# A change to a kernel

A Trainium2 kernel in raw Bass for eight cores. Each change is traced through the code before it is run; then its result is given, and at the end why.

## The inputs

From the reference program:

~~~python
kernel_name = 'mk_conv_seq_d1_conv_nchw192_8aa788'
_drawn_inputs = setup_inputs
def setup_inputs(seed: int = 0):
    np.random.seed(seed)
    _w = jnp.asarray
    def _rec_inputs():
        import jax
        import jax.numpy as jnp
        _gk = jax.random.key(seed)
        x = -0.0001538 + 1 * jax.random.normal(jax.random.fold_in(_gk, 1), (8, 192, 64, 64), jnp.float32)
        return x
    x = _rec_inputs()
    def _L0_conv_setup():
        import jax, jax.numpy as jnp
        import numpy as np
        LATENT = 96
        RDK = LATENT ** 0.5
        key = jax.random.key(seed)
        k1, k2, k3, k4, k5 = jax.random.split(key, 5)
        B, C, H, W = (8, 192, 64, 64)
        x = jax.random.normal(k1, (B, C, H, W), dtype=jnp.float32)
        Wt = jax.random.normal(k2, (3 * LATENT, C), dtype=jnp.float32) * 0.05
        bt = jax.random.normal(k3, (3 * LATENT,), dtype=jnp.float32) * 0.05
        Wd = jax.random.normal(k4, (C, LATENT), dtype=jnp.float32) * 0.05
        bd = jax.random.normal(k5, (C,), dtype=jnp.float32) * 0.05
        return {'x': x, 'Wt': Wt, 'bt': bt, 'Wd': Wd, 'bd': bd}
    _L0_conv_all = _L0_conv_setup()
    _L0_conv_in = {k: v for k, v in _L0_conv_all.items() if k in ('Wt', 'bt', 'Wd', 'bd', )}
    del _L0_conv_all
    return {
        "x": x,
        "L0_conv_Wt": _L0_conv_in["Wt"],
        "L0_conv_bt": _L0_conv_in["bt"],
        "L0_conv_Wd": _L0_conv_in["Wd"],
        "L0_conv_bd": _L0_conv_in["bd"],
    }
def setup_inputs(seed=0):
    import zlib
    import numpy as np
    out = dict(_drawn_inputs(seed))
    spreads = {}
    factors = {'L0_conv_Wt': 4.226}
    for name, (base, spread) in spreads.items():
        noise = np.random.default_rng([zlib.crc32(name.encode()), seed]).standard_normal(out[name].shape)
        drawn = base * np.exp(spread * noise) if base else spread * noise
        out[name] = jnp.asarray(drawn.astype(out[name].dtype))
    for name, factor in factors.items():
        out[name] = (out[name] * factor).astype(out[name].dtype)
    return out
~~~

## The kernel

This version passes the check below. Parts that the changes do not touch are left out, as marked.

~~~python
from contextlib import ExitStack
import numpy as np
import concourse.bass as bass
import concourse.mybir as mybir
from concourse.bass_utils import run_bass_kernel_spmd
F32 = mybir.dt.float32
F32R = mybir.dt.float32r
F16 = mybir.dt.float16
I32 = mybir.dt.int32
ALU = mybir.AluOpType
ACT = mybir.ActivationFunctionType
AX = mybir.AxisListType
P = 128
CHUNK = 512
def attention_conv_kernel(nc, x, x_parts, w_parts, wd, identity, out):
    C, N = x.shape
    L = wd.shape[0] - 1
    W3 = 3 * L
    R = C - P
    BIAS_LO = R + 32
    RB = BIAS_LO + 1
    HALVES = 2
    CH = C // HALVES
    CHUNKS = N // CHUNK
    QT = N // P
    KT = CHUNK // P
    MAXES = KT * CHUNKS
    V2 = 2 * L + 1
    ACC_STRIDE = CHUNK // 2
    HALF = CHUNK // 2
    END_ORDER = (1, 0)
    SCALE = float(L) ** -0.5
    P_SCALE_LOG = 10
    P_SHIFT = P_SCALE_LOG * float(np.log(2.0))
    C_LOG = int(np.ceil(np.log2(C)))
    QK_TOP_LOG = 11
    V_TOP_LOG = 14
    ROW_LOG = 15
    LS = L + 2
    LEAST = 2.0 ** -40
    EXPONENT_BITS = 0x7F800000
    KINDS = "qvk"
    WARM = 12
    WARM_BETWEEN = 6
    S_RING = 3
    FOUR = 4
    LO_AHEAD = 2
    M_RING = 2
    P_RING = 6
    LAG = 2
    IN_SECOND = (0, P - L - 2)
    IN_FIRST = (IN_SECOND[1], IN_SECOND[1] + P - L)
    THIRD = (IN_FIRST[1], L)
    THIRD_ROWS = THIRD[1] - THIRD[0]
    FIRST_QBS = (0, 2, 4, CHUNKS)
    FIRST = len(FIRST_QBS) - 1
    PASSES = [(0, KT * a, KT * b) for a, b in zip(FIRST_QBS, FIRST_QBS[1:])] + [(c, 0, QT) for c in range(1, CHUNKS)]
    LAST_PASS = len(PASSES) - 1
    BASE = [sum(end - first for _, first, end in PASSES[:p]) for p in range(len(PASSES) + 1)]
    TILES = BASE[-1]
    MAX_BASE = [b for b in BASE]
    PASS_OF = [p for p, (_, first, end) in enumerate(PASSES) for _ in range(first, end)]
    QK = [(name[0], int(name[1:])) for name in "k0 q0 q1 q2 q3 q4 q5 q6 q7 k1 k2 k5 k6 k7 k3 k4".split()]
    FROM_PSUM = 3
    RAW = [(name[0], int(name[1:])) for name in "v0 v1 q2 v2 q3 v3 q4 v4 q5 v5 k1 k2 q6 v6 q7 v7 k3 k4".split()]
    RAW_BANK = "m0 m1 a0 m0 a1 m1 a0 m0 a1 m1 a0 a1 a0 a1 a0 a1 a0 a1".split()
    TILES_MADE = [(name[0], int(name[1:])) for name in "k0 q0 q1 k5 k6 k7".split()]
    TILE_BANK = {"k0": "s0", "q0": "s1", "q1": "s2"}
    BY_BANK = [[u for u, name in enumerate(RAW_BANK) if name == of] for of in ("m0", "m1", "a0", "a1")]
    RAW_HEIR = {u: users[n - 1] for users in BY_BANK for n, u in enumerate(users) if n}
    Y_USES = [(name[0], int(name[1:])) for name in "v0 v1 v2 v3 v4 v5 v6 v7 f0 k5 k6 k7".split()]
    Y_AT = {(0, 2): ("v", 2), (0, 6): ("v", 3), (1, 1): ("v", 4), (1, 5): ("v", 5), (2, 1): ("v", 6), (2, 5): ("v", 7),
            (2, 9): ("k", 5), (2, 11): ("k", 6), (2, 13): ("k", 7)}
    FACTOR_AT = (2, 7)
    WD_AT = (3, 13)
    RAW_HI_AT = {(0, 0): ("q", 5), (0, 2): ("q", 6), (0, 4): ("q", 7), (0, 6): ("k", 1), (2, 7): ("k", 2),
                 (3, 9): ("k", 3), (3, 17): ("k", 4)}
    RAW_COPY_AT = {(0, 7): ("q", 4), (1, 2): ("q", 5), (1, 4): ("q", 6), (1, 6): ("q", 7), (2, 3): ("k", 1),
                   (2, 8): ("k", 2), (3, 10): ("k", 3), (3, 18): ("k", 4)}
    FIRST_RATES = (3, 5, 6, 6)
    EARLY_MAXES = 4
    AHEAD = 2
    MAX_AT = [{} for _ in PASSES]
    early = [(p, n) for p in range(1, FIRST) for n in range(BASE[p + 1] - BASE[p])] + [(FIRST, n) for n in range(MAXES)]
    early = early[EARLY_MAXES:]
    early_pairs = [(p, r) for p in range(FIRST) for r in range(0, BASE[p + 1] - BASE[p], 2)][:-AHEAD]
    for pair, rate in enumerate(FIRST_RATES):
        MAX_AT[0][2 * pair] = early[:rate]
        early = early[rate:]
    early_pairs = early_pairs[BASE[1] // 2:]
    for i, (p, r) in enumerate(early_pairs):
        MAX_AT[p][r] = early[i * len(early) // len(early_pairs):(i + 1) * len(early) // len(early_pairs)]
    end = BASE[FIRST] - BASE[FIRST - 1]
    for i in range(AHEAD):
        MAX_AT[FIRST - 1][end - 2 * AHEAD + 2 * i] = [(FIRST + 1, 2 * i), (FIRST + 1, 2 * i + 1)]
    FOURS = QT // FOUR
    def maxima_of_four(p, b):
        of, n = (p + 1, FOUR * (b + 1)) if b < FOURS - 1 else (p + 2, 0)
        return [(of, n + i) for i in range(FOUR)] if of <= LAST_PASS else []
    TURN_FOUR = 3
    PROJECT_FOURS = (4, 5)
    M_USES = [("max", n) for n in range(MAX_BASE[FIRST + 1] + FOUR)]
    for p in range(FIRST, LAST_PASS + 1):
        for b in range(FOURS):
            maxima = [("max", MAX_BASE[of] + n) for of, n in maxima_of_four(p, b)]
            M_USES += maxima[:-1]
            if b == TURN_FOUR and p < LAST_PASS:
                M_USES.append(("turn", p - FIRST))
            if b in PROJECT_FOURS and p < LAST_PASS:
                M_USES.append(("project", HALVES * (p - FIRST) + PROJECT_FOURS.index(b)))
            M_USES += maxima[-1:]
    M_USE_AT = {use: u for u, use in enumerate(M_USES)}
    def maxima_at(p, r):
        due = MAX_AT[p].get(r - r % 2, ())
        half = (len(due) + 3) // 2
        return due[r % 2:r % 2 + 1], due[2:half] if r % 2 == 0 else due[max(half, 2):]
    POOL_LO = list(range(BASE[1]))
    POOL_LO += [g for g in range(BASE[FIRST], TILES - 1) if (g - BASE[FIRST]) % FOUR == FOUR - 1]
    y_view = out.rearrange("(h c) n -> c h n", h=HALVES)
    x_view = x.rearrange("(h c) n -> c h n", h=HALVES)
    ctx = ExitStack()
    with ctx:
        def sb(name, shape, dt=F32):
            return ctx.enter_context(nc.sbuf_tensor(name, shape, dt))
        def bank(name):
            return ctx.enter_context(nc.psum_tensor(name, [P, CHUNK], F32))
        def sem(name):
            return ctx.enter_context(nc.semaphore(name))
        x_stage = sb("x_stage", [P, CHUNKS, 2, CHUNK])
        x_hi = sb("x_hi", [P, CHUNKS, 2, CHUNK], F32R)
        x_lo = sb("x_lo", [P, CHUNKS, 2, CHUNK], F32R)
        w_in = sb("w_in", [P, 3, W3])
        wd_in = sb("wd_in", [L + 1, C])
        wa_hi = sb("wa_hi", [P, W3], F32R)
        wa_lo = sb("wa_lo", [P, W3], F32R)
        wb_mix = sb("wb_mix", [P, W3], F32R)
        wb_bias = sb("wb_bias", [RB, W3], F32R)
        wd_hi = sb("wd_hi", [L + 1, C], F32R)
        wd_lo = sb("wd_lo", [L + 1, C], F32R)
        ident = sb("ident", [P, P])
        ones = sb("ones", [P, P])
        row_const = sb("row_const", [2, CHUNK], F16)
        x_part_max = sb("x_part_max", [P, CHUNKS])
        warm = sb("warm", [P, 1])
        stats = sb("stats", [P, P])
        stat_max = sb("stat_max", [P, 1])
        stat_diag = sb("stat_diag", [P, 3])
        stat_all = sb("stat_all", [P, 3])
        bound = sb("bound", [P, 1])
        inverse_bound = sb("inverse_bound", [P, 1])
        to_half = sb("to_half", [P, 1])
        v_to_half = sb("v_to_half", [P, 1])
        v_power = sb("v_power", [P, 1])
        s_scale = sb("s_scale", [P, 1])
        q_hi = sb("q_hi", [P, N], F16)
        q_lo = sb("q_lo", [P, N], F16)
        k_hi = sb("k_hi", [P, N + (FIRST - 1) * CHUNK], F16)
        k_lo = sb("k_lo", [P, N], F16)
        v_all = sb("v_all", [P, N])
        v_ops = sb("v_ops", [P, QT, V2 + 1], F16)
        v_copied = sb("v_copied", [P, KT, L])
        copied = sb("copied", [L, 3, CHUNK])
        part_max = sb("part_max", [P, KT, CHUNKS])
        neg_max = sb("neg_max", [P, KT])
        max_rows = sb("max_rows", [P, 2, KT], F16)
        minus_row = sb("minus_row", [LS, 1], F16)
        first_factor = sb("first_factor", [P, (FIRST - 1) * KT])
        acc_first = sb("acc_first", [P, FIRST - 1, KT, V2])
        p_hi = sb("p_hi", [P, P_RING, CHUNK], F16)
        p_lo = sb("p_lo", [P, P_RING, CHUNK], F16)
        acc_sb = sb("acc_sb", [P, KT, V2])
        inverse = sb("inverse", [P, KT])
        att = sb("att", [P, KT, L + 1])
        att_hi = sb("att_hi", [L + 1, CHUNK], F32R)
        att_lo = sb("att_lo", [L + 1, CHUNK], F32R)
        y_sb = x_stage[0:CH, CHUNKS - 2, :, :]
        q_third, k_third = (v_all[0:P // 2 + THIRD_ROWS, :].bitcast(F16)[:, half * N:(half + 1) * N] for half in range(2))
        p_full = x_stage[:, CHUNKS - 1, :, :]
        wa_in, wb_in, bias_in = (w_in[:, i, :] for i in range(3))
        s_bank = [bank(f"s_bank{i}") for i in range(S_RING)]
        acc_bank = [bank(f"acc_bank{i}") for i in range(2)]
        y_bank = bank("y_bank")
        m_bank = [bank(f"m_bank{i}") for i in range(M_RING)]
        by_name = {"s0": s_bank[0], "s1": s_bank[1], "s2": s_bank[2], "a0": acc_bank[0], "a1": acc_bank[1],
                   "m0": m_bank[0], "m1": m_bank[1]}
        later_s_bank = [s_bank[(BASE[FIRST] - S_RING + i) % S_RING] for i in range(S_RING)] + [y_bank]
        end_s_bank = m_bank
        end_turn_bank = [y_bank, m_bank[0]]
        end_y_bank = [s_bank[0:2], [s_bank[2], m_bank[1]]]
        wa_landed = sem("wa_landed")
        wb_landed = sem("wb_landed")
        bias_landed = sem("bias_landed")
        wd_landed = sem("wd_landed")
        ident_in = sem("ident_in")
        bias_rows = sem("bias_rows")
        x_ones_set = sem("x_ones_set")
        columns_set = sem("columns_set")
        w_hi_done = sem("w_hi_done")
        w_lo_done = sem("w_lo_done")
        x_in = [[sem(f"x_in{part}_{j}") for j in range(CHUNKS)] for part in range(2)]
        x_hi_done = sem("x_hi_done")
        xa_lo_done = sem("xa_lo_done")
        xb_lo_done = sem("xb_lo_done")
        x_max_done = sem("x_max_done")
        row_const_set = sem("row_const_set")
        q_rows_in = sem("q_rows_in")
        stat_done = sem("stat_done")
        stat_turned = sem("stat_turned")
        stat_spread = sem("stat_spread")
        scale_step = sem("scale_step")
        tile_made = sem("tile_made")
        raw_made = sem("raw_made")
        raw_out = sem("raw_out")
        tile_hi_done = sem("tile_hi_done")
        tile_lo_done = sem("tile_lo_done")
        tile_copied = sem("tile_copied")
        copy_lo_done = sem("copy_lo_done")
        v_turned = sem("v_turned")
        v_hi_done = sem("v_hi_done")
        v_copy_done = sem("v_copy_done")
        v_lo_done = sem("v_lo_done")
        wd_scaled = sem("wd_scaled")
        wd_hi_done = sem("wd_hi_done")
        wd_done = sem("wd_done")
        max_made = sem("max_made")
        max_taken = sem("max_taken")
        max_joined = sem("max_joined")
        max_rows_done = sem("max_rows_done")
        max_row_in = sem("max_row_in")
        keys_again = sem("keys_again")
        q_packed = sem("q_packed")
        k_packed = [sem(f"k_packed{c}") for c in range(CHUNKS)]
        factor_made = sem("factor_made")
        factor_done = sem("factor_done")
        first_joined = sem("first_joined")
        first_added = sem("first_added")
        s_made = sem("s_made")
        p_done = sem("p_done")
        p_lo_done = sem("p_lo_done")
        pool_lo_done = sem("pool_lo_done")
        pv_done = sem("pv_done")
        acc_out = [sem("acc_out0"), sem("acc_out1")]
        inverse_done = sem("inverse_done")
        acc_joined = sem("acc_joined")
        att_done = sem("att_done")
        att_turned = sem("att_turned")
        att_hi_done = sem("att_hi_done")
        att_lo_done = sem("att_lo_done")
# ... lines 249 to 265 left out
        HALVES_KNOWN = 7
        V_HALVES_KNOWN = 8
        S_SCALE_KNOWN = 9
        V_POWER_KNOWN = 10
        def half_cols(a):
            return slice(a * HALF, (a + 1) * HALF)
        def end_sums(s, c0, c1):
            return acc_bank[s // 2][:, (s % 2) * ACC_STRIDE + c0:(s % 2) * ACC_STRIDE + c1]
        def cols(j):
            return slice(j * CHUNK, (j + 1) * CHUNK)
        def pass_cols(p):
            return cols(p)
        def max_cols(p):
            return cols(0 if p < FIRST else p)
        def raw(kind, i):
            if kind == "v":
                return v_all[0:L, cols(i)]
            return x_stage[0:L, i - 2, 0, :] if kind == "q" else x_stage[0:L, i - 1, 1, :]
        def tile_bank(kind, i):
            name = f"{kind}{i}"
            if (kind, i) in RAW:
                return by_name[RAW_BANK[RAW.index((kind, i))]]
            return by_name[TILE_BANK[name]] if name in TILE_BANK else y_bank
        def wait_qk(eng, kind, i):
            u = QK.index((kind, i))
            if u < FROM_PSUM:
                eng.wait_ge(tile_lo_done, u + 1)
            else:
                eng.wait_ge(copy_lo_done, u - FROM_PSUM + 1)
        def s_of(g):
            if g >= BASE[LAST_PASS] and (g - BASE[LAST_PASS]) % (2 * FOUR) == 2 * FOUR - 1:
                return m_bank[1]
            return s_bank[g % S_RING] if g < BASE[FIRST] else later_s_bank[(g - BASE[FIRST]) % FOUR]
        def m_of(*use):
            return m_bank[M_USE_AT[use] % M_RING] if use in M_USE_AT else m_bank[0]
        def wait_m_free(eng, *use):
            if use not in M_USE_AT:
                eng.wait_ge(max_taken, MAXES * CHUNKS)
                eng.wait_ge(y_done, use[1] if use[0] == "project" else HALVES * use[1])
                return
            u = M_USE_AT[use]
            kind, n = M_USES[u - M_RING] if u >= M_RING else (None, 0)
# ... lines 308 to 313 left out
        def wait_later_s_free(eng, g):
            at = g - BASE[FIRST]
            of_last = g - BASE[LAST_PASS]
            if of_last == 2 * FOUR - 1:
                eng.wait_ge(max_taken, MAXES * CHUNKS)
                eng.wait_ge(y_done, HALVES * (CHUNKS - 2))
            elif of_last >= 2 * FOUR and of_last % FOUR == FOUR - 1:
                wait_s_free(eng, g - 2 * FOUR)
            elif at == FOUR - 1:
                eng.wait_ge(tile_copied, QK.index(("k", 7)) - FROM_PSUM + 1)
            else:
                wait_s_free(eng, g - (FOUR if at >= FOUR else S_RING))
        def wait_s_free(eng, g):
            if g in POOL_LO:
                eng.wait_ge(p_done, g + 1)
            else:
                eng.wait_ge(p_lo_done, g + 1 - sum(h <= g for h in POOL_LO))
        def wait_p_lo(eng, g):
            if g in POOL_LO:
                eng.wait_ge(pool_lo_done, POOL_LO.index(g) + 1)
            else:
                eng.wait_ge(p_lo_done, g + 1 - sum(h <= g for h in POOL_LO))
        def wait_y_free(eng, kind, i):
            at = Y_USES.index((kind, i))
            if at == 0:
                eng.wait_ge(scale_step, 3)
            elif Y_USES[at - 1][0] == "v":
                eng.wait_ge(v_copy_done, Y_USES[at - 1][1] + 1)
            elif Y_USES[at - 1][0] == "f":
                eng.wait_ge(factor_done, 1)
            else:
                eng.wait_ge(tile_copied, QK.index(Y_USES[at - 1]) - FROM_PSUM + 1)
        block = ctx.enter_context(nc.Block())
        @block.sync
        def _(sp):
            def load_x(j):
                for part in range(2):
                    sp.dma_start(x_stage[:, j, part, :], x_parts[:, part, cols(j)]).then_inc(x_in[part][j], 16)
            def move_max_rows(p):
                sp.wait_ge(max_rows_done, 2 * p + 2)
                for r in range(2):
                    rows = k_hi[L + r:L + r + 1, pass_cols(p)] if p < FIRST else k_lo[L + r:L + r + 1, cols(p - FIRST + 1)]
                    row = rows.rearrange("o (p t) -> o p t", t=KT)
                    sp.dma_start(row, max_rows[:, r, :]).then_inc(max_row_in, 16)
            def pack(hi, lo, third, hi_cols, at, landed):
                sp.dma_start(hi[L:P, hi_cols] if hi is k_hi else lo[L:P, at],
                             hi[IN_FIRST[0]:IN_FIRST[1], hi_cols]).then_inc(landed, 16)
                sp.dma_start(lo[LS:P, at] if hi is k_hi else hi[LS:P, at],
                             hi[IN_SECOND[0]:IN_SECOND[1], hi_cols]).then_inc(landed, 16)
                for half in range(2):
                    sp.dma_start(third[half * P // 2:half * P // 2 + THIRD_ROWS, at],
                                 hi[THIRD[0]:THIRD[1], hi_cols]).then_inc(landed, 16)
            def pack_q(half):
                sp.wait_ge(tile_hi_done, QK.index(("q", (half + 1) * CHUNKS // 2 - 1)) + 1)
                sp.wait_ge(v_turned, CHUNKS // 2)
                at = slice(half * N // 2, (half + 1) * N // 2)
                pack(q_hi, q_lo, q_third, at, at, q_packed)
            def pack_k(c):
                sp.wait_ge(tile_hi_done, QK.index(("k", c)) + 1)
                sp.wait_ge(v_turned, CHUNKS)
                pack(k_hi, k_lo, k_third, pass_cols(c + FIRST - 1), cols(c), k_packed[c])
            def load_x_res(c):
                if c >= 1:
                    sp.wait_ge(y_out, 16 * HALVES * c)
                else:
                    sp.wait_ge(xa_lo_done, CHUNKS - 1)
                    sp.wait_ge(xb_lo_done, CHUNKS - 1)
                    sp.wait_ge(x_max_done, CHUNKS - 1)
                sp.dma_start(y_sb[:, :, :], x_view[:, :, cols(c)]).then_inc(x_res_in, 16)
            def store_y(c):
                for h in range(HALVES):
                    sp.wait_ge(y_done, HALVES * c + h + 1)
                    sp.dma_start(y_view[:, h, cols(c)], y_sb[:, h, :]).then_inc(y_out, 16)
            sp.dma_start(w_in[:, 0, :], w_parts[:, 0, :]).then_inc(wa_landed, 16)
            for j in range(CHUNKS):
                load_x(j)
                if j == 2:
                    sp.dma_start(ident[:, :], identity).then_inc(ident_in, 16)
                if j == 4:
                    sp.wait_ge(row_const_set, 1)
                    rows = q_hi[L:LS, :].rearrange("r (j n) -> r j n", n=CHUNK)
                    sp.dma_start(rows, row_const[:, :].unsqueeze(1).broadcast_to([2, CHUNKS, CHUNK]))\
                        .then_inc(q_rows_in, 16)
            sp.dma_start(wd_in[:, :], wd).then_inc(wd_landed, 16)
            sp.wait_ge(tile_hi_done, 1)
            for p in range(1, FIRST):
                sp.dma_start(k_hi[0:L, pass_cols(p)], k_hi[0:L, pass_cols(0)]).then_inc(keys_again, 16)
            move_max_rows(0)
            load_x_res(0)
            for p in range(1, FIRST):
                move_max_rows(p)
                pack_q(p - 1)
            pack_k(1)
            for c in range(CHUNKS):
                if c + 1 < CHUNKS:
                    move_max_rows(c + FIRST)
                if c + 2 < CHUNKS:
                    pack_k(c + 2)
                if c >= 1:
                    store_y(c - 1)
                    load_x_res(c)
            for n, a in enumerate(END_ORDER):
                for h in range(HALVES):
                    sp.wait_ge(end_done, HALVES * n + h + 1)
                    at = slice((CHUNKS - 1) * CHUNK + a * HALF, (CHUNKS - 1) * CHUNK + (a + 1) * HALF)
                    sp.dma_start(y_view[:, h, at], y_sb[:, h, half_cols(a)]).then_inc(y_out, 16)
            sp.wait_ge(y_out, 16 * HALVES * (CHUNKS + 1))
        @block.gpsimd
        def _(pool):
            nc.gpsimd.memset(ones[:, :], 1.0).then_inc(columns_set, 1)
            nc.gpsimd.memset(stats[:, :], 0.0).then_inc(columns_set, 1)
            nc.gpsimd.memset(row_const[:, :], 2.0 ** ROW_LOG).then_inc(row_const_set, 1)
            pool.wait_ge(columns_set, 2)
            nc.gpsimd.memset(stats[:, 2:3], LEAST).then_inc(columns_set, 1)
            pool.wait_ge(columns_set, 3)
            nc.gpsimd.memset(x_lo[R:RB, :, 1, :].bitcast(F32), 1.0).then_inc(x_ones_set, 1)
            pool.wait_ge(x_ones_set, 1)
            nc.gpsimd.memset(v_ops[:, :, L:L + 1], 1.0).then_inc(columns_set, 1)
            pool.wait_ge(columns_set, 4)
            nc.gpsimd.memset(minus_row[L:LS, :], -2.0 ** ROW_LOG).then_inc(columns_set, 1)
            pool.wait_ge(columns_set, 5)
            for j in range(CHUNKS):
                pool.wait_ge(x_hi_done, 2 * j + 1)
                if j >= 1:
                    pool.wait_ge(xb_lo_done, j + 1)
                nc.gpsimd.tensor_tensor(x_lo[:, j, 0, :], x_stage[:, j, 0, :], x_hi[:, j, 0, :], ALU.subtract)\
                    .then_inc(xa_lo_done, 1)
            pool.wait_ge(xa_lo_done, CHUNKS)
            def copy_lo(kind, i):
                n = QK.index((kind, i)) - FROM_PSUM
                hi, lo = (q_hi, q_lo) if kind == "q" else (k_hi, k_lo)
                at = max_cols(i + FIRST - 1) if kind == "k" else cols(i)
                src = raw(kind, i) if (kind, i) in RAW else copied[:, i - 5, :]
                pool.wait_ge(tile_copied, n + 1)
                nc.gpsimd.tensor_tensor(lo[0:L, cols(i)], src, hi[0:L, at], ALU.subtract)\
                    .then_inc(copy_lo_done, 1)
            def copied_v_lo(i):
                tiles = slice(i * KT, (i + 1) * KT)
                pool.wait_ge(v_copy_done, i + 1)
                nc.gpsimd.tensor_tensor(v_ops[:, tiles, L + 1:V2], v_copied[:, :, :], v_ops[:, tiles, 0:L],
                                        ALU.subtract).then_inc(v_lo_done, 1)
            def pool_lo(g):
                n = POOL_LO.index(g)
                pool.wait_ge(p_done, g + 1)
                nc.gpsimd.tensor_tensor(p_lo[:, g % P_RING, :], p_full[:, n % 2, :], p_hi[:, g % P_RING, :],
                                        ALU.subtract).then_inc(pool_lo_done, 1)
            def first_parts(p):
                for half in range(2):
                    pool.wait_ge(acc_out[half], p + 1)
                nc.gpsimd.tensor_tensor(acc_first[:, p, :, 0:L], acc_first[:, p, :, 0:L], acc_first[:, p, :, L + 1:V2],
                                        ALU.add).then_inc(first_joined, 1)
            copied_v_lo(0)
            pool.wait_ge(max_rows_done, 2)
            copy_lo("q", 2)
            copy_lo("q", 3)
            copied_v_lo(1)
            pool_lo(0)
            pool_lo(1)
            pool_lo(2)
            copied_v_lo(2)
            pool_lo(3)
            pool_lo(4)
            pool_lo(5)
            copied_v_lo(3)
            pool_lo(6)
            pool_lo(7)
            first_parts(0)
            copy_lo("q", 4)
            copied_v_lo(4)
            copy_lo("q", 5)
            copy_lo("q", 6)
            copied_v_lo(5)
            copy_lo("q", 7)
            pool.wait_ge(wd_landed, 16)
            pool.wait_ge(scale_step, V_POWER_KNOWN)
            nc.gpsimd.tensor_tensor(wd_in[0:L, :], wd_in[0:L, :], v_power[0:L, :].broadcast_to([L, C]), ALU.mult)\
                .then_inc(wd_scaled, 1)
            first_parts(1)
            copied_v_lo(6)
            copy_lo("k", 1)
            copied_v_lo(7)
            pool.wait_ge(first_joined, FIRST - 1)
            pool.wait_ge(factor_done, 1)
            nc.gpsimd.tensor_tensor(acc_first[:, :, :, 0:L + 1].rearrange("p f s v -> p (f s) v"),
                                    acc_first[:, :, :, 0:L + 1].rearrange("p f s v -> p (f s) v"),
                                    first_factor[:, :].unsqueeze(2).broadcast_to([P, (FIRST - 1) * KT, L + 1]),
                                    ALU.mult).then_inc(first_joined, 1)
            copy_lo("k", 2)
            for c in range(CHUNKS - 1):
                lo_tiles = [g for g in POOL_LO if BASE[c + FIRST] <= g < BASE[c + FIRST + 1]]
                for g in lo_tiles[0:1]:
                    pool_lo(g)
                for half in range(2):
                    pool.wait_ge(acc_out[half], c + FIRST)
                nc.gpsimd.tensor_tensor(acc_sb[:, :, 0:L], acc_sb[:, :, 0:L], acc_sb[:, :, L + 1:V2], ALU.add)\
                    .then_inc(acc_joined, 1)
                pool.wait_ge(acc_joined, c + 1)
                if c == 0:
                    pool.wait_ge(first_joined, FIRST)
                    for p in range(FIRST - 1):
                        nc.gpsimd.tensor_tensor(acc_sb[:, :, 0:L + 1], acc_sb[:, :, 0:L + 1],
                                                acc_first[:, p, :, 0:L + 1], ALU.add).then_inc(first_added, 1)
                        pool.wait_ge(first_added, p + 1)
                    for g in lo_tiles[1:2]:
                        pool_lo(g)
                pool.wait_ge(inverse_done, c + 1)
                if c >= 1:
                    pool.wait_ge(att_turned, c)
                nc.gpsimd.tensor_tensor(att[:, :, :], acc_sb[:, :, 0:L + 1],
                                        inverse[:, :].unsqueeze(2).broadcast_to([P, KT, L + 1]), ALU.mult)\
                    .then_inc(att_done, 1)
                if c == 0:
                    for n, i in enumerate((5, 6, 7, 3, 4)):
                        for g in lo_tiles[2 + n:3 + n]:
                            if n == 4:
                                pool.wait_ge(max_rows_done, 2 * (c + FIRST) + 4)
                            pool_lo(g)
                        copy_lo("k", i)
                        if n == 1:
                            pool.wait_ge(wd_scaled, 1)
                            pool.wait_ge(wd_hi_done, 1)
                            nc.gpsimd.tensor_tensor(wd_lo[:, :], wd_in[:, :], wd_hi[:, :], ALU.subtract)\
                                .then_inc(wd_done, 1)
                    for g in lo_tiles[7:]:
                        pool_lo(g)
                else:
                    for n, g in enumerate(lo_tiles[1:], 1):
                        if n == FOURS - 2 and c + FIRST < LAST_PASS:
                            pool.wait_ge(max_rows_done, 2 * (c + FIRST) + 4)
                        pool_lo(g)
        @block.tensor
        def _(pe):
            def max_product(p, n):
                number = MAX_BASE[p] + n
                kt, qb = n % KT, PASSES[p][1] // KT + n // KT
                if p < FIRST and kt == 0:
                    pe.wait_ge(tile_hi_done, QK.index(("q", qb)) + 1)
                if p >= FIRST and n == 0:
                    pe.wait_ge(tile_hi_done, QK.index(("k", p - FIRST + 1)) + 1)
                if number < M_RING:
                    pe.wait_ge(raw_out, BY_BANK[number][-1] + 1)
                else:
                    wait_m_free(pe, "max", number)
                k = k_hi[0:L, max_cols(p)].rearrange("l (p t) -> l t p", t=KT)
                nc.tensor.matmul(m_of("max", number)[:, :], k[:, kt, :], q_hi[0:L, cols(qb)],
                                 start=True, stop=True).then_inc(max_made, 1)
            def multiply_ones(count):
                for _ in range(count):
                    nc.tensor.matmul(y_bank[:, 0:P], ones[:, :], ones[:, :], start=True, stop=True)
            def make_tile(kind, i, begin=0, end=5):
                s = slice(KINDS.index(kind) * L, (KINDS.index(kind) + 1) * L)
                first = (kind, i) == ("k", 0)
                o = tile_bank(kind, i)[0:L, :]
                if begin == 0:
                    if (kind, i) in RAW:
                        if RAW.index((kind, i)) in RAW_HEIR:
                            pe.wait_ge(raw_out, RAW_HEIR[RAW.index((kind, i))] + 1)
                    elif (kind, i) in Y_USES:
                        wait_y_free(pe, kind, i)
                    if first:
                        pe.wait_ge(w_hi_done, 1)
                    pe.wait_ge(x_hi_done, 2 * i + 1)
                    nc.tensor.matmul(o, wa_hi[:, s], x_hi[:, i, 0, :], start=True, stop=False)
                if begin <= 1 < end:
                    if first:
                        pe.wait_ge(w_lo_done, 1)
                    nc.tensor.matmul(o, wa_lo[:, s], x_hi[:, i, 0, :], start=False, stop=False)
                if begin <= 2 < end:
                    if first:
                        multiply_ones(WARM_BETWEEN)
                        pe.wait_ge(w_lo_done, 2)
                    pe.wait_ge(x_hi_done, 2 * i + 2)
                    nc.tensor.matmul(o, wb_mix[:, s], x_hi[:, i, 1, :], start=False, stop=False)
                if begin <= 3 < end:
                    if first:
                        pe.wait_ge(w_lo_done, 3)
                        pe.wait_ge(x_ones_set, 1)
                    pe.wait_ge(xb_lo_done, i + 1)
                    nc.tensor.matmul(o, wb_bias[:, s], x_lo[0:RB, i, 1, :], start=False, stop=False)
                if end == 5:
                    pe.wait_ge(xa_lo_done, i + 1)
                    nc.tensor.matmul(o, wa_hi[:, s], x_lo[:, i, 0, :], start=False, stop=True)\
                        .then_inc(raw_made if (kind, i) in RAW else tile_made, 1)
            def turn_stats():
                pe.wait_ge(ident_in, 16)
                pe.wait_ge(columns_set, 3)
                pe.wait_ge(stat_done, 3)
                nc.tensor.transpose(y_bank[:, 0:P], stats[:, :], ident[:, :]).then_inc(stat_turned, 1)
            def spread_stats():
                pe.wait_ge(scale_step, 2)
                nc.tensor.matmul(y_bank[:, P:P + 3], ones[:, :], stat_diag[:, :], start=True, stop=True)\
                    .then_inc(stat_spread, 1)
            def turn_v(i):
                pe.wait_ge(raw_out, RAW.index(("v", i)) + 1)
                wait_y_free(pe, "v", i)
                for t in range(KT):
                    q = slice(i * CHUNK + t * P, i * CHUNK + (t + 1) * P)
                    last = nc.tensor.transpose(y_bank[:, t * L:(t + 1) * L], v_all[0:L, q], ident[0:L, 0:L])
                last.then_inc(v_turned, 1)
            def first_drop():
                wait_y_free(pe, "f", 0)
                for n in range((FIRST - 1) * KT):
                    for p, sign in ((FIRST - 1, q_hi[L:LS, 0:1]), (n // KT, minus_row[L:LS, :])):
                        keys = slice(pass_cols(p).start + n % KT * P, pass_cols(p).start + (n % KT + 1) * P)
                        last = nc.tensor.matmul(y_bank[:, n:n + 1], k_hi[L:LS, keys], sign, start=p == FIRST - 1,
                                                stop=p < FIRST - 1)
                last.then_inc(factor_made, 1)
            def lo_scores(g):
                p = PASS_OF[g]
                c, first, _ = PASSES[p]
                t = first + g - BASE[p]
                if g >= S_RING:
                    wait_s_free(pe, g - S_RING)
                else:
                    pe.wait_ge(tile_lo_done, g + 1)
                if g == BASE[p]:
                    wait_qk(pe, "k", c)
                    if 1 <= p < FIRST:
                        pe.wait_ge(keys_again, 16 * (FIRST - 1))
                if c == 0 and t % KT == 0:
# ... lines 634 to 638 left out
            def full_scores(g, dst, begin, end, start, stop):
                p = PASS_OF[g]
                c = p - FIRST + 1
                t = g - BASE[p]
                q = slice(t * P, (t + 1) * P)
                nc.tensor.matmul(dst, q_lo[:, q], k_hi[:, pass_cols(p).start + begin:pass_cols(p).start + end],
                                 start=start, stop=False)
                last = nc.tensor.matmul(dst, q_hi[:, q], k_lo[:, c * CHUNK + begin:c * CHUNK + end], start=False,
                                        stop=stop)
                if stop:
                    last.then_inc(s_made if g < TILES - 1 else end_s_made, 1)
            def third_scores(g, half, dst, begin, end, start, stop):
                p = PASS_OF[g]
                c = p - FIRST + 1
                t = g - BASE[p]
                rows = slice(half * P // 2, half * P // 2 + THIRD_ROWS)
                last = nc.tensor.matmul(dst, q_third[rows, t * P:(t + 1) * P],
                                        k_third[rows, c * CHUNK + begin:c * CHUNK + end], start=start, stop=stop)
                if stop:
                    last.then_inc(s_made, 1)
            def later_waits(p):
                wait_qk(pe, "k", p - FIRST + 1)
                if p == FIRST:
                    pe.wait_ge(q_packed, 16 * 2 * FOUR)
                pe.wait_ge(k_packed[p - FIRST + 1], 16 * FOUR)
                pe.wait_ge(max_row_in, 32 * (p + 1))
            def hi_scores(g):
                p = PASS_OF[g]
                t = PASSES[p][1] + g - BASE[p]
                if g == 0:
                    pe.wait_ge(columns_set, 5)
                    pe.wait_ge(q_rows_in, 16)
                if g == BASE[p]:
                    pe.wait_ge(max_row_in, 32 * (p + 1))
                q = slice(t * P, (t + 1) * P)
                dst = s_bank[g % S_RING][:, :]
                nc.tensor.matmul(dst, q_hi[0:LS, q], k_hi[0:LS, pass_cols(p)], start=False, stop=True)\
                    .then_inc(s_made, 1)
            def key_sums(g, s):
# ... lines 678 to 684 left out
                for part, (parts, width) in enumerate((hi, lo) if starts else (lo, hi)):
                    last = nc.tensor.matmul(acc_bank[s // 2][:, a:a + width], parts[:, g % P_RING, k],
                                            v_ops[:, t, 0:width], start=(starts and s % 2 == 0 and part == 0),
                                            stop=(stops and s % 2 == 1 and part == 1), skip_group_check=True)
                return last
            def add_pv(g):
                p = PASS_OF[g]
# ... lines 692 to 703 left out
            def add_last_pv():
                for n, a in enumerate(END_ORDER):
                    pe.wait_ge(end_p_lo_done, n + 1)
                    for s in range(2 * a, 2 * a + 2):
                        last = key_sums(TILES - 1, s)
                    last.then_inc(end_pv_done, 1)
            def turn_att(c):
                pe.wait_ge(att_done, c + 1)
                wait_m_free(pe, "turn", c)
                for s in range(KT):
                    last = nc.tensor.transpose(m_of("turn", c)[0:L + 1, s * P:(s + 1) * P], att[:, s, :], ident[:, :])
                last.then_inc(att_turned, 1)
            def project(c, h):
                if h == 0:
                    pe.wait_ge(att_lo_done, c + 1)
                    if c == 0:
                        pe.wait_ge(wd_done, 1)
                wait_m_free(pe, "project", HALVES * c + h)
                s = slice(h * CH, (h + 1) * CH)
                o = m_of("project", HALVES * c + h)[0:CH, :]
                nc.tensor.matmul(o, wd_hi[:, s], att_hi[:, :], start=True, stop=False)
                nc.tensor.matmul(o, wd_lo[:, s], att_hi[:, :], start=False, stop=False)
                nc.tensor.matmul(o, wd_hi[:, s], att_lo[:, :], start=False, stop=True).then_inc(y_made, 1)
# ... lines 727 to 785 left out
            for p in range(FIRST, LAST_PASS + 1):
                for b in range(FOURS):
                    g0 = BASE[p] + FOUR * b
                    due = maxima_of_four(p, b)
                    sums = [g for g in range(g0 - FOUR, g0) if g >= BASE[FIRST] - LAG]
                    ends = g0 + FOUR == TILES
                    if b == 0:
                        later_waits(p)
                    for g in (g0, g0 + 1):
                        wait_later_s_free(pe, g)
                        full_scores(g, s_of(g)[:, :], 0, CHUNK, True, False)
                        if len(sums) < FOUR and g == g0:
                            add_pv(sums[0])
                            max_product(*due[0])
# ... lines 800 to 811 left out
                    else:
                        third_scores(g0 + 3, 1, s_of(g0 + 3)[:, :], 0, CHUNK, True, False)
                    if len(sums) == FOUR:
                        for of, i in due[0:1]:
                            max_product(of, i)
# ... lines 817 to 821 left out
                    for of, i in due[1:2]:
                        max_product(of, i)
                    if len(sums) < FOUR:
                        add_pv(sums[1])
                        max_product(*due[2])
                    if not ends:
                        full_scores(g0 + 3, s_of(g0 + 3)[:, :], 0, CHUNK, False, True)
                    if len(sums) == FOUR:
                        add_pv(sums[1])
                        for of, i in due[2:3]:
# ... lines 832 to 837 left out
                    for of, i in due[3:]:
                        max_product(of, i)
                    if len(sums) == FOUR:
                        add_pv(sums[3])
            for g in range(TILES - FOUR, TILES - 1):
                add_pv(g)
            add_last_pv()
# ... lines 845 to 863 left out
        def _(act):
# ... lines 865 to 867 left out
            def split_x(j, part):
                act.wait_ge(x_in[part][j], 16)
                nc.scalar.activation(x_hi[:, j, part, :], x_stage[:, j, part, :], ACT.Copy).then_inc(x_hi_done, 1)
            def tile_hi(kind, i):
                act.wait_ge(tile_made, TILES_MADE.index((kind, i)) + 1)
                src = tile_bank(kind, i)[0:L, :]
                dst = q_hi[0:L, cols(i)] if kind == "q" else k_hi[0:L, max_cols(i + FIRST - 1)]
                scale = half_scale
                nc.scalar.activation(dst, src, ACT.Copy, scale=scale).then_inc(tile_hi_done, 1)
                if QK.index((kind, i)) >= FROM_PSUM:
                    nc.scalar.activation(copied[:, i - 5, :], src, ACT.Copy, scale=scale).then_inc(tile_copied, 1)
            def raw_to_sbuf(kind, i):
                act.wait_ge(raw_made, RAW.index((kind, i)) + 1)
                if kind == "q":
                    act.wait_ge(xa_lo_done, i - 1)
                    act.wait_ge(x_max_done, i - 1)
                if kind == "k":
                    act.wait_ge(xb_lo_done, i)
                    act.wait_ge(x_max_done, i)
                nc.scalar.activation(raw(kind, i), tile_bank(kind, i)[0:L, :], ACT.Copy).then_inc(raw_out, 1)
            def raw_hi(kind, i):
                act.wait_ge(raw_out, RAW.index((kind, i)) + 1)
                dst = q_hi[0:L, cols(i)] if kind == "q" else k_hi[0:L, max_cols(i + FIRST - 1)]
                nc.scalar.activation(dst, raw(kind, i), ACT.Copy, scale=half_scale).then_inc(tile_hi_done, 1)
            def raw_copy(kind, i):
                act.wait_ge(tile_hi_done, QK.index((kind, i)) + 1)
                nc.scalar.activation(raw(kind, i), raw(kind, i), ACT.Copy, scale=half_scale).then_inc(tile_copied, 1)
            def turned_v_hi(i):
                act.wait_ge(v_turned, i + 1)
                src = y_bank[:, 0:KT * L].rearrange("p (t l) -> p t l", t=KT)
                if i == 0:
                    act.wait_ge(scale_step, V_HALVES_KNOWN)
                    nc.scalar.reg_load(v_half_scale, v_to_half[0:1, 0:1].bitcast(I32))
                scale = v_half_scale
                nc.scalar.activation(v_ops[:, i * KT:(i + 1) * KT, 0:L], src, ACT.Copy, scale=scale)\
                    .then_inc(v_hi_done, 1)
                if i >= 1:
                    act.wait_ge(v_lo_done, i)
                nc.scalar.activation(v_copied[:, :, :], src, ACT.Copy, scale=scale).then_inc(v_copy_done, 1)
            def acc_to_sbuf(p):
                act.wait_ge(pv_done, BASE[p + 1])
                if p >= FIRST:
                    act.wait_ge(att_done, p - FIRST + 1)
                dst = acc_sb if p >= FIRST - 1 else acc_first[:, p, :, :]
                nc.scalar.activation(dst[:, 0:2, :],
                                     acc_bank[0][:, :].rearrange("p (s v) -> p s v", s=2)[:, :, 0:V2], ACT.Copy)\
                    .then_inc(acc_out[0], 1)
            def turned_att_hi(c):
                act.wait_ge(att_turned, c + 1)
                if c >= 1:
                    act.wait_ge(y_made, HALVES * c)
                nc.scalar.activation(att_hi[:, :], m_of("turn", c)[0:L + 1, :], ACT.Copy).then_inc(att_hi_done, 1)
            def exponentials(g):
# ... lines 921 to 924 left out
                nc.scalar.activation(p_hi[:, g % P_RING, :], s, ACT.Exp, bias=P_SHIFT, scale=exp_scale)
                if g in POOL_LO:
                    n = POOL_LO.index(g)
                    if n >= 2:
                        act.wait_ge(pool_lo_done, n - 1)
# ... lines 930 to 933 left out
            def last_exponentials():
                g = TILES - 1
                act.wait_ge(pv_done, g - P_RING + 1)
                for n, a in enumerate(END_ORDER):
                    act.wait_ge(end_s_made, n + 1)
                    s = end_s_bank[a][:, 0:HALF]
                    nc.scalar.activation(p_hi[:, g % P_RING, half_cols(a)], s, ACT.Exp, bias=P_SHIFT, scale=exp_scale)
                    nc.scalar.activation(s, s, ACT.Exp, bias=P_SHIFT, scale=exp_scale).then_inc(end_p_done, 1)
# ... lines 942 to 977 left out
            act.wait_ge(xb_lo_done, CHUNKS)
            for g in range(TILES):
                p = PASS_OF[g]
                r = g - BASE[p]
                if g == TILES - 1:
                    last_exponentials()
                else:
                    exponentials(g)
                if p >= 1 and r == (LAG - 1 if p < FIRST else FOUR - 1):
                    acc_to_sbuf(p - 1)
                if (p, r) in Y_AT:
# ... lines 989 to 1001 left out
                if (p, r) == WD_AT:
                    act.wait_ge(wd_scaled, 1)
                    nc.scalar.activation(wd_hi[:, :], wd_in[:, :], ACT.Copy).then_inc(wd_hi_done, 1)
                if p >= FIRST and r == FOUR * TURN_FOUR + FOUR - 1:
                    turned_att_hi(p - FIRST)
            act.wait_ge(att_turned, CHUNKS - 1)
# ... lines 1008 to 1017 left out
        def _(dve):
            def take_max(p, n):
                number = MAX_BASE[p] + n
                kt, qb = n % KT, PASSES[p][1] // KT + n // KT
                dve.wait_ge(max_made, number + 1)
                nc.vector.tensor_reduce(part_max[:, kt, qb:qb + 1], m_of("max", number)[:, :], axis=AX.X,
                                        op=ALU.max).then_inc(max_taken, 1)
            def join_max(p):
                dve.wait_ge(max_taken, MAX_BASE[p + 1])
                nc.vector.tensor_reduce(neg_max[:, :], part_max[:, :, 0:PASSES[p][2] // KT], axis=AX.X, op=ALU.max,
                                        negate=True).then_inc(max_joined, 1)
            def split_max(p):
                dve.wait_ge(max_joined, p + 1)
                if p >= 1:
                    dve.wait_ge(max_row_in, 32 * p)
                nc.vector.tensor_scalar(max_rows[:, 0, :], neg_max[:, :], 2.0 ** -ROW_LOG, None, ALU.mult)\
                    .then_inc(max_rows_done, 1)
                dve.wait_ge(max_rows_done, 2 * p + 1)
                nc.vector.scalar_tensor_tensor(max_rows[:, 1, :], neg_max[:, :], 2.0 ** -ROW_LOG,
                                               max_rows[:, 0, :], ALU.mult, ALU.subtract).then_inc(max_rows_done, 1)
            def take_due(p, of, n):
                take_max(of, n)
                if p < FIRST and MAX_BASE[of] + n + 1 == MAX_BASE[of + 1]:
                    join_max(of)
                    split_max(of)
            def x_maximum(j):
                for part in range(2):
                    dve.wait_ge(x_in[part][j], 16)
                nc.vector.tensor_reduce(x_part_max[:, j:j + 1], x_stage[:, j, :, :], axis=AX.XY, op=ALU.max,
                                        apply_absolute_value=True).then_inc(x_max_done, 1)
            def weight_bounds():
                dve.wait_ge(wa_landed, 16)
                dve.wait_ge(columns_set, 3)
                nc.vector.tensor_reduce(stats[:, 1:2], w_in[:, 0:2, :], axis=AX.XY, op=ALU.max,
                                        apply_absolute_value=True).then_inc(stat_done, 1)
                nc.vector.tensor_reduce(stats[R:RB, 2:3], bias_in[R:RB, :], axis=AX.X, op=ALU.max,
                                        apply_absolute_value=True).then_inc(stat_done, 1)
            def xb_lo(j):
                dve.wait_ge(x_hi_done, 2 * j + 2)
                nc.vector.tensor_tensor(x_lo[0:R, j, 1, :], x_stage[0:R, j, 1, :], x_hi[0:R, j, 1, :], ALU.subtract)\
                    .then_inc(xb_lo_done, 1)
            def x_all_maximum():
                dve.wait_ge(x_max_done, CHUNKS)
                nc.vector.tensor_reduce(stats[:, 0:1], x_part_max[:, :], axis=AX.X, op=ALU.max).then_inc(stat_done, 1)
# ... lines 1062 to 1086 left out
            def held_lo(kind, i):
                u = QK.index((kind, i))
                hi, lo = (q_hi, q_lo) if kind == "q" else (k_hi, k_lo)
                dve.wait_ge(tile_hi_done, u + 1)
                nc.vector.scalar_tensor_tensor(lo[0:L, cols(i)], tile_bank(kind, i)[0:L, :],
                                               to_half[0:L, :], hi[0:L, cols(i)], ALU.mult,
                                               ALU.subtract).then_inc(tile_lo_done, 1)
            def acc_to_sbuf(p):
                dve.wait_ge(pv_done, BASE[p + 1])
                if p >= FIRST:
                    dve.wait_ge(att_done, p - FIRST + 1)
                dst = acc_sb if p >= FIRST - 1 else acc_first[:, p, :, :]
                nc.vector.tensor_copy(dst[:, 2:4, :],
                                      acc_bank[1][:, :].rearrange("p (s v) -> p s v", s=2)[:, :, 0:V2])\
                    .then_inc(acc_out[1], 1)
            def invert(c):
                if c == 0:
                    dve.wait_ge(first_added, FIRST - 1)
                else:
                    for half in range(2):
                        dve.wait_ge(acc_out[half], c + FIRST)
                nc.vector.reciprocal(inverse[:, :], acc_sb[:, :, L]).then_inc(inverse_done, 1)
            def turned_att_lo(c):
                dve.wait_ge(att_hi_done, c + 1)
                nc.vector.tensor_tensor(att_lo[:, :], m_of("turn", c)[0:L + 1, :], att_hi[:, :], ALU.subtract)\
                    .then_inc(att_lo_done, 1)
            def add_x(c, h):
                if h == 0:
                    dve.wait_ge(x_res_in, 16 * (c + 1))
                dve.wait_ge(y_made, HALVES * c + h + 1)
                nc.vector.tensor_tensor(y_sb[:, h, :], m_of("project", HALVES * c + h)[0:CH, :], y_sb[:, h, :],
                                        ALU.add).then_inc(y_done, 1)
            def lo_exponentials(g):
                dve.wait_ge(p_done, g + 1)
                nc.vector.tensor_tensor(p_lo[:, g % P_RING, :], s_of(g)[:, :], p_hi[:, g % P_RING, :],
                                        ALU.subtract).then_inc(p_lo_done, 1)
            def last_lo_exponentials():
                g = TILES - 1
                for n, a in enumerate(END_ORDER):
                    dve.wait_ge(end_p_done, n + 1)
                    nc.vector.tensor_tensor(p_lo[:, g % P_RING, half_cols(a)], end_s_bank[a][:, 0:HALF],
                                            p_hi[:, g % P_RING, half_cols(a)], ALU.subtract).then_inc(end_p_lo_done, 1)
# ... lines 1129 to 1161 left out
            for g in range(BASE[FIRST]):
# ... lines 1163 to 1167 left out
                if r == LAG - 1 and p >= 1:
                    acc_to_sbuf(p - 1)
                if g not in POOL_LO:
                    lo_exponentials(g)
                if r % 2:
                    for of, n in due[3:]:
                        take_due(p, of, n)
            for p in range(FIRST, LAST_PASS + 1):
                for b in range(FOURS):
                    g0 = BASE[p] + FOUR * b
                    due = maxima_of_four(p, b)
                    for of, n in due[0:1]:
# ... lines 1180 to 1191 left out
                    for of, n in due[3:]:
                        take_max(of, n)
                    if g0 + FOUR == TILES:
                        last_lo_exponentials()
                    elif g0 + 3 not in POOL_LO:
                        lo_exponentials(g0 + 3)
                    if b == 0:
# ... lines 1199 to 1231 left out
def build_program(C, N, L):
    nc = bass.Bass("TRN2", target_bir_lowering=False)
    shapes = {"x": [C, N], "x_parts": [P, 2, N], "w_parts": [P, 3, 3 * L], "wd": [L + 1, C], "identity": [P, P]}
    args = [nc.dram_tensor(n, s, F32, kind="ExternalInput").ap() for n, s in shapes.items()]
    out = nc.dram_tensor("y", [C, N], F32, kind="ExternalOutput").ap()
    attention_conv_kernel(nc, *args, out)
    return nc
def in_parts(rows):
    return np.stack([rows[:P], np.concatenate([rows[P:], rows[P:]])], axis=1)
def kernel(x, L0_conv_Wt, L0_conv_bt, L0_conv_Wd, L0_conv_bd):
    x = np.asarray(x)
    w, bt, wd, bd = (np.asarray(a) for a in (L0_conv_Wt, L0_conv_bt, L0_conv_Wd, L0_conv_bd))
    B, C, H, W = x.shape
# ... lines 1245 to 1253 left out
    r = run_bass_kernel_spmd(nc, in_maps, core_ids=list(range(B)))
    return np.stack([core["y"] for core in r.results]).reshape(B, C, H, W)
~~~

## The check

Each version is built for the chip and then run in the instruction-level simulator with its race detector on. The run must end, and the outputs must be finite and agree with the reference within bounds. A version can fail by a data race, a semaphore race, a deadlock, NaN or inf, wrong values, a read of memory that it has not written, or a refusal by the build. The simulator fills memory that was never written with NaN and refuses most reads of bytes that still belong to an earlier tile. The race detector takes semaphore waits and drains, with what follows from them, as order. Queue order serves between TensorE's matmuls and transposes, except in the row-tile case below; on another engine it does not order a compute instruction's write after an earlier compute instruction's read, whatever the distance. It also counts as data races, when nothing orders them, two engines on one PSUM bank and 32-partition quadrant, reads included; two matmuls from different row tiles of one tiling mode into one bank and quadrant; and two Pool instructions in which different Q7 cores both read or both write the same 16 partitions, the cores being counted from each operand's start partition. A wait on an engine's compute instruction covers its earlier compute instructions. Most reads of SBUF or PSUM bytes last written under another tensor's name are refused, padding included.

## Change 1, to the kernel above

~~~diff
--- before.py
+++ after.py
@@ -115,7 +115,7 @@
         half = (len(due) + 3) // 2
         return due[r % 2:r % 2 + 1], due[2:half] if r % 2 == 0 else due[max(half, 2):]
     POOL_LO = list(range(BASE[1]))
-    POOL_LO += [g for g in range(BASE[FIRST], TILES - 1) if (g - BASE[FIRST]) % FOUR == FOUR - 1]
+    POOL_LO += [g for g in range(BASE[FIRST], TILES - 1) if (g - BASE[FIRST]) % (2 * FOUR) == FOUR - 1]
     y_view = out.rearrange("(h c) n -> c h n", h=HALVES)
     x_view = x.rearrange("(h c) n -> c h n", h=HALVES)
     ctx = ExitStack()
@@ -453,6 +453,8 @@
                 nc.gpsimd.tensor_tensor(v_ops[:, tiles, L + 1:V2], v_copied[:, :, :], v_ops[:, tiles, 0:L],
                                         ALU.subtract).then_inc(v_lo_done, 1)
             def pool_lo(g):
+                if g not in POOL_LO:
+                    return
                 n = POOL_LO.index(g)
                 pool.wait_ge(p_done, g + 1)
                 nc.gpsimd.tensor_tensor(p_lo[:, g % P_RING, :], p_full[:, n % 2, :], p_hi[:, g % P_RING, :],
@@ -500,7 +502,7 @@
                                     ALU.mult).then_inc(first_joined, 1)
             copy_lo("k", 2)
             for c in range(CHUNKS - 1):
-                lo_tiles = [g for g in POOL_LO if BASE[c + FIRST] <= g < BASE[c + FIRST + 1]]
+                lo_tiles = range(BASE[c + FIRST] + FOUR - 1, min(BASE[c + FIRST + 1], TILES - 1), FOUR)
                 for g in lo_tiles[0:1]:
                     pool_lo(g)
                 for half in range(2):
~~~

### Trace

1. Hunks in order.
 - `POOL_LO`'s second part now takes tiles with `(g - BASE[FIRST]) % 8 == 3` instead of `% 4 == 3`. This touches `p_lo`, `p_full`, `p_lo_done`, `pool_lo_done`, `y_bank` and `m_bank[1]`.
 - `pool_lo` returns early for a tile outside the list.
 - `lo_tiles` becomes a `range` with step 4, used only as slices.

2. Numbers. `PASSES` has first passes of 8, 8 and 16 tiles, then seven of 32. BASE = 0, 8, 16, 32, 64, ..., 224, 256; FIRST = 3, LAST_PASS = 9. Per later pass, Pool keeps relative tiles 3, 11, 19, 27 and drops 7, 15, 23, 31. 255 was never in the list.

3. Is `lo_tiles` the same sequence as before? c=0: range(35, 64, 4) = 35, ..., 63, eight entries. c=6: range(227, 255, 4) = 227, ..., 251, seven entries. Both match the old lists, so `lo_tiles[2 + n:3 + n]` and `n == FOURS - 2` hit the same tiles. The waits on `max_rows_done` precede index 6, relative 27, still a Pool tile. Slicing a range is legal.

4. Who makes `p_lo` for dropped tiles? DVE: `elif g0 + 3 not in POOL_LO: lo_exponentials(g0 + 3)`. Relative 7 is g=39: it waits `p_done` 40 and subtracts `p_hi` from `s_of(39)`. This needs the full exponential left in the score bank. `exponentials` is partly left out; its printed branch is `if g in POOL_LO`, so membership decides the destination. Its other branch is not printed.

5. Counts. `wait_s_free` and `wait_p_lo` use `g + 1 - sum(h <= g for h in POOL_LO)`. For g=39 the list holds 0..7 and 35, so the target is 40-9 = 31. DVE has done 8..34 (27 tiles) and 36..39 (4): 31. g=254: 255 minus 8 and 28 is 219, and DVE does 24 + 7*28 - 1 = 219. Only DVE increments `p_lo_done`. The counts agree.

6. `p_full` ring: ACT and Pool both use `POOL_LO.index(g)`. g=35 has n=8, slot 0, waiting `pool_lo_done` 7, thus tile 6's read. g=43 has n=9, slot 1, waiting 8. The last, g=251, has n=35, waiting 34. Each slot's former reader is covered.

7. Score bank reuse. g=39 sits in `y_bank`; g=43 calls `wait_s_free(39)`, now p_lo_done 31, covering DVE's read. In the last pass relative 7, 15, 23 are in `m_bank[1]` and now have a DVE reader. Relative 15 waits on 7 through `g - 2 * FOUR`. Relative 7 waits for 256 maxima and `y_done` 12. For `turn` and `project` of c=6, `m_of` gives `m_bank[0]`, apart from these reads.

8. Could the final half scores, in `end_s_bank = m_bank`, overtake DVE's read of g=247? Their waits are partly in unprinted lines. However, block 6 adds `sums[3]` = 247, which requires its `p_lo`; `add_pv` is partly left out, but that operand is DVE's output. Block 7 follows on PE.

9. `p_lo` slot reuse: DVE writing slot 39 % 6 = 3 follows tile 33. `lo_exponentials` waits on `p_done`, and ACT's own start is held by `pv_done`, as the printed last version shows (`g - P_RING + 1`). The order passes PE to ACT to DVE.

10. Deadlock? Additions on DVE fall only in odd blocks. There it needs exp(g0+3), so pv_done g0-2, meaning `sums[1]`. PE issues `full_scores(g0 + 3)` and then `add_pv(sums[1])`; those sums need `p_lo` of earlier blocks. DVE takes `due[3:]` before the new item; PE issues it before `add_pv(sums[3])`. In block 3, `turned_att_hi` follows the exponentials on ACT and needs no later DVE item. Even block 0, which precedes the accumulator copy, is unchanged. No cycle appears; `wait_m_free` is partly unseen and unaltered.

11. Removed Pool waits on `p_done`: did others rely on them? `copy_lo` keeps `tile_copied`; `wd_lo` keeps `wd_scaled` and `wd_hi_done`; the att product keeps `inverse_done` and `att_turned`. Pool reaching `wd_hi_done` sooner holds nothing: ACT sets it at relative 13, and its next `p_full` need, relative 19, is `pool_lo_done` of relative 3.

12. Legality: DVE takes one PSUM input and one SBUF input, fp16 output in SBUF, an existing form. The PSUM page of the Trainium skill forbids two engines on one bank and quadrant; ACT finishes before `p_done`, DVE before PE's reuse.

13. Weighing: no fault is found. The riskiest new access is DVE's read of `m_bank[1]` in the last pass, closed by `wait_s_free(eng, g - 2 * FOUR)` for relative 7 and 15, and for g=247 by `sums[3]` as in step 8. The forecast is a pass, the residue being the unseen branch of `exponentials`.

Verdict before the run: it passes the check (chance of passing: 91 in 100).

### Result

The version passed the check. It also gave the right result on a Trainium2 chip.

## Why change 1 passed

A near version deadlocked:

~~~text
DeadlockException: Deadlock detected!
simulate(): machine quiescent with 5 timeline(s) still parked — deadlock:
  Core 0: ACT waits for PE, PE waits for PL, PL waits for ACT.
  Core 0: ACT is stuck at I-5238 (EventSemaphore, just before kernel.py:925): s_made (Sem169) is 52 and must be >= 53. PE I-1643 (Matmult, kernel.py:655) would add 1, but comes 24 instructions after I-1619, where PE is stuck; 202 more instructions would add to it.
  Core 0: PE is stuck at I-1619 (EventSemaphore, just before kernel.py:724): wd_done (Sem149) is 0 and must be >= 1. PL I-333 (TensorTensor, kernel.py:535) would add 1, but comes 6 instructions after I-327, where PL is stuck.
[cut]
~~~

From that version to this one:

~~~diff
--- before.py
+++ after.py
@@ -454,4 +454,6 @@
                                         ALU.subtract).then_inc(v_lo_done, 1)
             def pool_lo(g):
+                if g not in POOL_LO:
+                    return
                 n = POOL_LO.index(g)
                 pool.wait_ge(p_done, g + 1)
@@ -501,5 +503,5 @@
             copy_lo("k", 2)
             for c in range(CHUNKS - 1):
-                lo_tiles = [g for g in POOL_LO if BASE[c + FIRST] <= g < BASE[c + FIRST + 1]]
+                lo_tiles = range(BASE[c + FIRST] + FOUR - 1, min(BASE[c + FIRST + 1], TILES - 1), FOUR)
                 for g in lo_tiles[0:1]:
                     pool_lo(g)
~~~

Pool must finish `wd_lo` before PE can pass `pe.wait_ge(wd_done, 1)` in `project(0, 0)`, so the `p_done` waits placed ahead of it must be for early tiles. In c=0 the slices `lo_tiles[2 + n:3 + n]` choose them by position. The line `range(BASE[c + FIRST] + FOUR - 1, ..., FOUR)` keeps positions 35, 39, 43, 47, 51, 55, 59, 63. The guard `if g not in POOL_LO: return` then skips 39 and 47. The latest tile before `wd_lo` is 43, needing `p_done` 44.

The near version filtered the thinned `POOL_LO`, giving 35, 43, 51, 59. At n=1 Pool met tile 59, needing `p_done` 60, before `wd_lo`. In the message Pool is stuck at I-327 and `wd_lo` is I-333, six later. That matches `pool_lo(59)`, `copy_lo("k", 6)` and the `wd_scaled` and `wd_hi_done` waits in between, so tile 59 is the likely wait; the message prints no `p_done` value. ACT waits for `s_made` 53, that is tile 52, and PE waits for `wd_done`. The cycle closes. The rule comes from code and message: ahead of its own output, an in-order queue must not wait for a tile that lies behind that output. The tiles dropped from Pool are made by DVE through `not in POOL_LO`, with matching counts.

The trace in hindsight. The forecast was right. Step 3 decided it, by showing that the range gives the same sequence at every slice. It stopped at the `max_rows_done` waits, though. Step 11 checked what `wd_lo` waits for, but no step followed `wd_done` to `project(0, 0)`, the edge that deadlocked the near version. Step 13 ranked DVE's read of `m_bank[1]` first instead.

The counts 31 and 219, `y_done` 12 and the `p_full` slots recount correctly. Steps 4 and 8 rested partly on left-out lines of `exponentials` and `add_pv`, and step 10 on `wait_m_free`. The simulator pass settles the doubt about the other `exponentials` branch there; the correct chip result agrees.

To carry over. When a list that other code slices by position is thinned, recompute which tile each slice yields. Then check that no wait placed before an output another engine needs, here `wd_done`, has moved to a tile behind that output.
